# A change to a kernel

A Trainium2 kernel in raw Bass. Each change is traced through the code before it is run; then its result is given, and at the end why.

## The inputs

From the reference program:

~~~python
kernel_name = 'mk_adaln_d1_jaxref_r4_51b11c'
_drawn_inputs = setup_inputs
def setup_inputs(seed: int=0):
    np.random.seed(seed)
    _w = jnp.asarray
    def _L0_attn_setup():
        import jax, jax.numpy as jnp
        import numpy as np
        EMBED_DIM = 256
        NUM_HEADS = 16
        HEAD_DIM = EMBED_DIM // NUM_HEADS
        key = jax.random.key(seed)
        k1, k2, k3, k4 = jax.random.split(key, 4)
        B, S, D = (2, 512, EMBED_DIM)
        x = jax.random.normal(k1, (B, S, D), dtype=jnp.float32)
        xpos = jax.random.randint(k2, (B, S), 0, 512, dtype=jnp.int32)
        qkv_w = jax.random.normal(k3, (3 * D, D), dtype=jnp.float32) * D ** (-0.5)
        proj_w = jax.random.normal(k4, (D, D), dtype=jnp.float32) * D ** (-0.5)
        proj_b = jnp.zeros((D,), dtype=jnp.float32)
        return {'x': x, 'xpos': xpos, 'qkv_w': qkv_w, 'proj_w': proj_w, 'proj_b': proj_b}
    _L0_attn_in = _L0_attn_setup()
    def _L0_ffn_setup():
        import jax, jax.numpy as jnp
        import numpy as np
        B, T, D, H, R, N = (16, 256, 256, 64, 64, 8)
        key = jax.random.key(seed)
        ks = jax.random.split(key, 8)
        s = lambda k, shape, fan: jax.random.normal(k, shape, jnp.float32) / np.sqrt(fan)
        return {'x': jax.random.normal(ks[0], (B, T, D), jnp.float32), 'W_base': s(ks[1], (D, D), D), 'b_base': jnp.zeros((D,), jnp.float32), 'W_enc': s(ks[2], (N, D, H), D), 'b_enc': jnp.zeros((N, H), jnp.float32), 'W_dec': s(ks[3], (N, H, D), H), 'b_dec': jnp.zeros((N, D), jnp.float32), 'W_down': s(ks[4], (N, D, R), D), 'b_down': jnp.zeros((N, R), jnp.float32), 'W_up': s(ks[5], (N, R, D), R), 'b_up': jnp.zeros((N, D), jnp.float32), 'connected_idx': jnp.arange(N, dtype=jnp.int32)}
    _L0_ffn_in = _L0_ffn_setup()
    _L0_c = _w((lambda *s: np.random.randn(*s).astype(np.float32) * 0.05)(4, 256))
    _L0_wmod = _w((lambda *s: np.random.randn(*s).astype(np.float32) * 0.05)(256, 6 * 256) * 256 ** (-0.5))
    _d = {'L0_attn_x': _L0_attn_in['x'], 'L0_attn_xpos': _L0_attn_in['xpos'], 'L0_attn_qkv_w': _L0_attn_in['qkv_w'], 'L0_attn_proj_w': _L0_attn_in['proj_w'], 'L0_attn_proj_b': _L0_attn_in['proj_b'], 'L0_ffn_W_base': _L0_ffn_in['W_base'], 'L0_ffn_b_base': _L0_ffn_in['b_base'], 'L0_ffn_W_enc': _L0_ffn_in['W_enc'], 'L0_ffn_b_enc': _L0_ffn_in['b_enc'], 'L0_ffn_W_dec': _L0_ffn_in['W_dec'], 'L0_ffn_b_dec': _L0_ffn_in['b_dec'], 'L0_ffn_W_down': _L0_ffn_in['W_down'], 'L0_ffn_b_down': _L0_ffn_in['b_down'], 'L0_ffn_W_up': _L0_ffn_in['W_up'], 'L0_ffn_b_up': _L0_ffn_in['b_up'], 'L0_ffn_connected_idx': _L0_ffn_in['connected_idx'], 'L0_c': _L0_c, 'L0_wmod': _L0_wmod}
    _x0 = _d['L0_attn_x']
    _d['L0_attn_x'] = jax.random.normal(jax.random.fold_in(jax.random.key(seed), 1), (4, 1024, 256), dtype=_x0.dtype)
    del _x0
    return _d
def setup_inputs(seed=0):
    import zlib
    import numpy as np
    out = dict(_drawn_inputs(seed))
    spreads = {'L0_attn_proj_b': (0.0, 0.565),
     'L0_ffn_b_base': (0.0, 0.316),
     'L0_ffn_b_enc': (0.0, 0.1),
     'L0_ffn_b_dec': (0.0, 0.1),
     'L0_ffn_b_down': (0.0, 0.472),
     'L0_ffn_b_up': (0.0, 0.343)}
    factors = {'L0_attn_qkv_w': 2.818, 'L0_attn_proj_w': 2.766}
    for name, (base, spread) in spreads.items():
        noise = np.random.default_rng([zlib.crc32(name.encode()), seed]).standard_normal(out[name].shape)
        drawn = base * np.exp(spread * noise) if base else spread * noise
        out[name] = jnp.asarray(drawn.astype(out[name].dtype))
    for name, factor in factors.items():
        out[name] = (out[name] * factor).astype(out[name].dtype)
    return out
~~~

## The kernel

This version passes the check below. Parts that the changes do not touch are left out, as marked.

~~~python
from contextlib import ExitStack
import concourse.bass as bass
from concourse import mybir
F = mybir.dt.float32
R = mybir.dt.float32r
I32 = mybir.dt.int32
U32 = mybir.dt.uint32
ACT = mybir.ActivationFunctionType
ALU = mybir.AluOpType
AX = mybir.AxisListType
NB, T, D = 4, 1024, 256
NH, HD = 16, 16
NE, H = 8, 64
QC = 48
# ... lines 15 to 29 stand in the diff
    def emit(self, eng):
        seen = {}
        for after, fn, sem in self.ops:
            for s, n in after:
# ... lines 34 to 37 left out
            if sem is not None:
                ins.then_inc(sem, 1)
class Landing:
    def __init__(self, sem):
        self.sem, self.n = sem, 0
    def ev(self):
        return (self.sem, self.n)
def adaln_block(nc, x, wqkvT, wpT, pb, wbase, bbase, wenc, benc, bencc, wdec, wdecT, bdecT,
                wdown, bdown, wup, bup, cidx, cT, wmod, consts, out):
    ctx = ExitStack()
    with ctx:
        def sb(name, shape, dt=F):
            return ctx.enter_context(nc.sbuf_tensor(name, shape, dt))
        def sem(name):
            return ctx.enter_context(nc.semaphore(name))
        pM = ctx.enter_context(nc.psum_tensor("pM", [128, 2, 512], F))
        pE = ctx.enter_context(nc.psum_tensor("pE", [128, NEB, 512], F))
        pO = ctx.enter_context(nc.psum_tensor("pO", [128, 512], F))
        pX = ctx.enter_context(nc.psum_tensor("pX", [128, 5 - NEB, 512], F))
        modd = nc.dram_tensor("modd", [NB, 6 * D], F, kind="Internal").ap()
        QO = sb("QO", [128, 2, 4, T], R)
        KO = sb("KO", [128, 2, 4, T], R)
        V = sb("V", [128, 2, 8, NH, HD + 1])
        P = sb("P", [128, 2, 4, 512])
        hi = sb("hi", [128, T], R)
        lo = sb("lo", [128, T], R)
        osb = sb("osb", [128, 512])
        Atok = sb("Atok", [128, 8, D])
        xin = sb("xin", [128, 2, D])
        h1T = sb("h1T", [128, 2, T])
        h2T = sb("h2T", [128, 2, T])
        x2 = sb("x2", [128, 8, D])
        X = sb("X", [128, 8, D + 2])
# ... lines 71 to 76 left out
        wbg = sb("wbg", [128, 2, D])
# ... lines 78 to 84 left out
        bc = sb("bc", [128, 4, D])
        pbb = sb("pbb", [128, D])
        nbe = sb("nbe", [128, 512])
        cst = sb("cst", [128, 138])
        cT_s = sb("cT_s", [128, 2, NB])
# ... lines 90 to 98 stand in the diff
        nh = sb("nh", [128, 8])
        mx = sb("mx", [128, 2, 16, 2])
        mxc = sb("mxc", [128, 16])
        mhl = sb("mhl", [128, 2, 32])
        mh = sb("mh", [128, 16], R)
# ... lines 104 to 117 left out
        be = sb("be", [128, 4, 8])
        bec = sb("bec", [128, 4])
# ... lines 120 to 126 left out
        ident = cst[:, 0:128]
        bmask = cst[:, 128:130]
        iota8 = cst[0:1, 130:138]
        wmod_s = Hb[:, 0:6, :].rearrange("p a b -> p (a b)").rearrange("p (c n) -> p c n", c=2)
        wdT_s = Hb[:, 6:8, :]
        AT = Hb[:, 0:4, :].rearrange("p a b -> p (a b)").rearrange("p (c n) -> p c n", c=2)
        gt = Atok[0:NB, 0:4, :].rearrange("p (a b) n -> p a b n", a=2)
        modr = X[0:NB, :, :].rearrange("p a b -> p (a b)")
# ... lines 135 to 146 stand in the diff
                self.t, self.ev, self.held, self.at = t, None, False, 0
            def free(self, ev):
                self.ev, self.held = ev, False
        banks = [Bank(pX[:, i, :]) for i in range(5 - NEB)]
        spare = [Bank(pM[:, i, :]) for i in range(2)] + [Bank(pE[:, i, :]) for i in range(NEB)]
        turn = [0]
        use = {"banks": banks + spare}
        def grab():
            bk = min((x for x in use["banks"] if not x.held), key=lambda x: x.at)
            turn[0] += 1
# ... lines 157 to 171 stand in the diff
                dma("w0", wd[:, :, 0:D], wdec.rearrange("(c p) n -> p c n", p=128)),
                dma("w1", wdT_s, wdecT.rearrange("(c p) n -> p c n", p=128)),
                dma("w2", bec[:, :], bencc),
                dma("w3", bdT[:, :, :], bdecT.rearrange("(c p) n -> p c n", p=128)),
# ... lines 176 to 185 left out
        ev_nh = pool.do(lambda e: e.memset(nh[:, :], -0.5))
# ... lines 187 to 189 left out
        ev_pone = pool.do(lambda e: e.memset(pf, 1.0), ev_vone)
        for half in (0, 1):
            for slot in (0, 1):
                ev_kone = dma("kone", KO[64 * half + QC:64 * half + QM, slot, :, :].bitcast(F), pf, ev_pone)
        ev_po = dve.do(lambda e: e.memset(pO[:, :], 0.0))
        c8 = cT_s[:, :, :].rearrange("p a b -> p (a b)")
        e1 = act.do(lambda e: e.activation(sg[:, 0, :], c8, ACT.Exp, scale=-1.0), ev_cT)
# ... lines 197 to 282 stand in the diff
            for _ in range(n):
                while moving:
                    try:
                        next(moving[0])
                        break
                    except StopIteration:
                        moving.pop(0)
        e_done = {}
        def qk_group(b, o, w, half):
            def f():
                bk = grab()
                r0 = 256 * w + 128 * o
                for c in range(2):
                    a = mm(bk.t[:, :], wqkv_s[:, c, r0:r0 + 128], h1T[:, c, 512 * half:512 * half + 512],
                           ev_wqkv, *after(bk.ev), h1_ready[b][2 * half + 1], start=c == 0, stop=c == 1,
                           inc=c == 1)
                    if c == 0:
                        yield
# ... lines 301 to 329 stand in the diff
        def v_group(b, k):
            def f():
                bk = grab()
                for t in range(2):
                    for c in range(2):
                        tt = 2 * k + t
# ... lines 336 to 347 left out
        m_last = {}
        m_rows = {}
        mx_free = [None, None]
        def operand(buf, gi, j, rows, sl):
            base = 64 * (j % 2)
            return buf[base:base + rows, (gi // 2) % 2, 2 * (gi % 2) + j // 2, sl]
        def m_tile(i):
            hq, k = divmod(i, 32)
            gi, c = divmod(hq, 2)
            k, kh = divmod(k, 2)
# ... lines 358 to 376 stand in the diff
            bk = grab()
            gi, c = divmod(hq, 2)
# ... lines 379 to 393 stand in the diff
            gi, u = divmod(U, 16)
            c, kb = divmod(u, 8)
            s = e_count[0] % NEB
# ... lines 397 to 403 stand in the diff
            last["E"][s] = g
            exp_ev[U] = g
        def pv(U):
            gi, u = divmod(U, 16)
# ... lines 408 to 420 left out
        at_ev = {}
        def o_turn(U):
            bk = grab()
            gi, u = divmod(U, 16)
            c, b, g = u // 8, gi // 4, gi % 4
            for k in range(4):
                a = tr(bk.t[:, 128 * k:128 * k + 128], osb[:, 128 * k:128 * k + 128], ident,
                       last["osb_in"], *after(bk.ev), inc=k == 3)
            last["osb"] = a
            v = bk.t[:, :].rearrange("p (k j e) -> p k j e", k=4, j=4)
            a = dve.do(lambda e: e.reciprocal(rec[:, :, :], v[:, :, :, HD]), a)
# ... lines 432 to 441 stand in the diff
                c, th = k // 2, k % 2
                for t in range(4):
                    a = tr(bk.t[:, 128 * t:128 * t + 128], Atok[:, 4 * th + t, 128 * c:128 * c + 128], ident,
                           last["Atok"], *after(bk.ev), inc=t == 3)
                at_ev[(b, k)] = a
                a = act.do(lambda e: e.activation(AT[:, c, 512 * th:512 * th + 512], bk.t[:, :], ACT.Copy),
                           *after(a, st.get("Hread"), st.get("setup")))
                bk.free(a)
                st["AT"] = a
            return f
        def prep(b):
# ... lines 453 to 460 stand in the diff
                            *after(st["bc"], st["w"][4], st.get("proj")))
                a = pool.do(lambda e: e.tensor_tensor(bc[:, 0, :], pbb[:, :], bc[:, 0, :], ALU.mult), a,
                            st["w"][7])
                pool.do(lambda e: e.tensor_tensor(wbg[:, :, :], wb_s[:, :, :], gb, ALU.mult), st["w"][5],
                        *after(st.get("outmm")))
                for t in range(8):
                    st["x2"] = pool.do(lambda e, t=t: e.tensor_tensor(x2[:, t, :], x2[:, t, :], bc[:, 0, :],
                                                                      ALU.add), ev, a)
            return f
        def proj(b, k):
            def f():
                bk = grab()
                for t in range(2):
                    for c in range(2):
                        tt = 2 * k + t
                        a = mm(bk.t[:, 256 * t:256 * t + 256], AT[:, c, 128 * tt:128 * tt + 128], wpg[:, c, :],
                               st["AT"], st["x2"], *after(bk.ev), start=c == 0, stop=c == 1,
                               inc=c == 1 and t == 1)
                    if t == 0:
                        yield
                st["proj"] = a
                sl = x2[:, 2 * k:2 * k + 2, :]
                a = dve.do(lambda e: e.tensor_tensor(sl, bk.t[:, :].rearrange("p (t n) -> p t n", t=2), sl,
                                                     ALU.add), a)
# ... lines 485 to 501 stand in the diff
                evs = []
                for t in (2 * k, 2 * k + 1):
                    if t % 2:
# ... lines 505 to 511 stand in the diff
                        out=X[:, t, 0:D], in0=X[:, t, 0:D], scalar=rs2[:, 1, t:t + 1], in1=bc[:, 1, :],
                        op0=ALU.mult, op1=ALU.add), evs[i])
                st[("X", k)] = a
                for t in (2 * k, 2 * k + 1):
# ... lines 516 to 521 left out
        def x_turn(b, k):
            def f():
                bk = grab()
                c, th = k % 2, k // 2
                for t in range(4):
                    a = tr(bk.t[:, 128 * t:128 * t + 128], X[:, 4 * th + t, 128 * c:128 * c + 128], ident,
# ... lines 528 to 534 stand in the diff
        def enc(b, t):
            def f():
                bk = grab()
                for c in range(2):
                    a = mm(bk.t[:, :], h2T[:, c, 128 * t:128 * t + 128], wenc_s[:, c, :], st[("h2T", t // 4)],
                           st["w"][6], *after(bk.ev), start=c == 0, stop=c == 1, inc=c == 1)
                    if c == 0:
                        yield
                a = dve.do(lambda e: e.tensor_tensor(Hb[:, t, :], bk.t[:, :], nbe[:, :], ALU.max),
                           *after(a, st["nbe"], st["proj"], st.get("Hread")))
                bk.free(a)
                st["H"] = a
            return f
        def gram_c(b, p):
            def f():
                bk = grab()
                for t in range(8):
                    a = mm(bk.t[:, 0:D + 2], Hb[:, t, 128 * p:128 * p + 128], X[:, t, :], st["H"], *after(bk.ev),
                           st["xone"], start=t == 0, stop=t == 7, inc=t == 7)
                    if t in (1, 3, 5):
                        yield
                st["Xread"] = a
                a = dve.do(lambda e: e.tensor_tensor_reduce(junk[:, :], bk.t[:, 0:D + 2], wd[:, p, :], 1.0, 0.0,
                                                            ALU.mult, ALU.add, accC[:, p:p + 1]),
                           *after(a, st["wd"], st.get("junk"), st.get("acc_read")))
                bk.free(a)
                st["junk"] = a
            return f
        def gram_a(b, p):
            def f():
                bk = grab()
                for t in range(8):
                    a = mm(bk.t[:, 0:128], Hb[:, t, 128 * p:128 * p + 128], Hb[:, t, 128 * p:128 * p + 128],
                           st["H"], *after(bk.ev), start=t == 0, stop=t == 7, inc=t == 7)
                    if t == 3:
                        yield
                st["Hread"] = a
                a = dve.do(lambda e: e.tensor_tensor_reduce(junk[:, 0:128], bk.t[:, 0:128], ww[:, p, :], 1.0, 0.0,
                                                            ALU.mult, ALU.add, accA[:, p:p + 1]),
                           *after(a, st["ww"], st.get("junk"), st.get("acc_read")))
                bk.free(a)
                st["junk"] = a
# ... lines 577 to 618 left out
        def fetch(b):
            def f():
                vals = {}
                def dyn(place, dst, src, *evs):
                    if place not in places:
                        places[place] = Landing(sem("d_" + place))
                    p = places[place]
                    p.n += 16
                    sp.do(lambda e: e.dma_start(dst, src(vals["v"])).then_inc(p.sem, 16), *evs, inc=False)
# ... lines 628 to 645 left out
        def mid_mm(b, half):
            def f():
                bk = grab()
                for c in range(2):
                    a = mm(bk.t[0:H, :], wdn[:, c, :], h2T[:, c, 512 * half:512 * half + 512], st["sel"],
                           *after(bk.ev), start=c == 0, stop=c == 1, inc=c == 1)
                    if c == 0:
                        yield
                st["midmm"] = a
                a = act.do(lambda e: e.activation(mid[0:H, :], bk.t[0:H, :], ACT.Relu, bias=bdn[:, 0:1]),
                           *after(a, st.get("outmm")))
                bk.free(a)
# ... lines 658 to 672 stand in the diff
                    if t == 0:
                        yield
                st["outmm"] = a
                sl = x2[:, 2 * k:2 * k + 2, :]
                a = dve.do(lambda e: e.tensor_tensor(sl, bk.t[:, :].rearrange("p (t n) -> p t n", t=2), sl,
                                                     ALU.add), a)
                bk.free(a)
                st["x2_out"] = dma("out", out.rearrange("b (t p) d -> b p t d", p=128)[b, :, 2 * k:2 * k + 2, :],
                                   sl, a)
# ... lines 682 to 690 stand in the diff
                    a = mm(bk.t[:, 8 * c:8 * c + 8], wd[:, p, 128 * c:128 * c + 128], be[:, p, :], g,
                           st["w"][0], *after(bk.ev), start=p == 0, stop=p == 3, inc=p == 3)
            a = dve.do(lambda e: e.tensor_tensor(bT[:, :, :], bk.t[:, 0:16].rearrange("p (c n) -> p c n", c=2),
# ... lines 694 to 701 left out
        def setup_b():
# ... lines 703 to 738 left out
        def at(U, *fs):
            plan.setdefault(U, []).extend(fs)
        def ln1_at(b, k, U):
            at(U, ln1_load(b, k))
            at(U + 2, ln1_stats(b, k))
            at(U + 3, ln1_norm(b, k))
            at(U + 5, ln1_turn(b, k))
# ... lines 746 to 763 stand in the diff
                    at(B + u, enc(q, t))
                for p, (u, v) in enumerate(((27, 30), (31, 35), (36, 39), (40, 45))):
                    at(B + u, gram_c(q, p))
# ... lines 767 to 782 stand in the diff
                at(B + 33, qk_group(b + 1, 0, 0, 0))
                at(B + 34, qk_group(b + 1, 0, 0, 1))
                at(B + 42, qk_group(b + 1, 0, 1, 0))
                at(B + 43, qk_group(b + 1, 0, 1, 1))
# ... lines 787 to 803 stand in the diff
        def m_some(n):
            nonlocal m_next
            for _ in range(n):
# ... lines 807 to 820 stand in the diff
                while going:
                    try:
                        next(going[0])
                        break
                    except StopIteration:
                        going.pop(0)
        def pieces(fs):
            for f in fs:
                g = f()
# ... lines 830 to 847 stand in the diff
                    step()
            if U:
                pv(U - 1)
        pv(NU - 1)
        for bk, ev in zip(spare, last["M"] + last["E"]):
            bk.ev = ev
        use["banks"] = banks + spare
        o_turn(NU - 1)
        for U in sorted(k for k in plan if k >= NU):
# ... lines 857 to 863 stand in the diff
            sp.emit(e)
        @block.tensor
        def _(e):
            pe.emit(e)
        @block.vector
        def _(e):
            dve.emit(e)
        @block.scalar
        def _(e):
            act.emit(e)
        @block.gpsimd
        def _(e):
# ... lines 876 to 907 left out
~~~

## The check

Each version is built for the chip and then run in the instruction-level simulator with its race detector on. The run must end, and the outputs must be finite and agree with the reference within bounds. A version can fail by a data race, a semaphore race, a deadlock, NaN or inf, wrong values, a read of memory that it has not written, or a refusal by the build. The simulator fills memory that was never written with NaN and refuses most reads of bytes that still belong to an earlier tile.

## Change 1, to the kernel above

~~~diff
--- before.py
+++ after.py
@@ -15,15 +15,16 @@
 QM = QC + 2
 NEB = 3
 LA = 4
-MD = 1
-MV = 1
-MJ = 2
+LB = 10
+SLACK = 1.2
+SLIP = 0.3
 UB = 64
 EPS = 1e-5
 class Queue:
     def __init__(self, sem):
-        self.sem, self.n, self.ops = sem, 0, []
-    def do(self, fn, *after, inc=True):
+        self.sem, self.n, self.ops, self.work = sem, 0, [], 0.0
+    def do(self, fn, *after, inc=True, cost=0.25):
+        self.work += cost
         self.n += inc
         self.ops.append((after, fn, self.sem if inc else None))
         return (self.sem, self.n)
@@ -90,9 +91,9 @@
         sg = sb("sg", [128, 3, 2 * NB])
         modT = sb("modT", [128, 4, NB])
         ones = sb("ones", [128, 8])
-        st1 = sb("st1", [128, 2, 6])
-        mv1 = sb("mv1", [128, 2, 2])
-        rs1 = sb("rs1", [128, 2, 2])
+        st1 = sb("st1", [128, 4, 2, 6])
+        mv1 = sb("mv1", [128, 4, 2, 2])
+        rs1 = sb("rs1", [128, 4, 2, 2])
         st2 = sb("st2", [128, 8, 6])
         mv2 = sb("mv2", [128, 8, 2])
         rs2 = sb("rs2", [128, 2, 8])
@@ -135,12 +136,12 @@
         pe, act, dve, pool = (Queue(sem(n)) for n in ("s_pe", "s_act", "s_dve", "s_pool"))
         sp = Queue(None)
         places = {}
-        def dma(place, dst, src, *after):
+        def dma(place, dst, src, *after, q=None):
             if place not in places:
                 places[place] = Landing(sem("d_" + place))
             p = places[place]
             p.n += 16
-            sp.do(lambda e: e.dma_start(dst, src).then_inc(p.sem, 16), *after, inc=False)
+            (q or sp).do(lambda e: e.dma_start(dst, src).then_inc(p.sem, 16), *after, inc=False)
             return p.ev()
         class Bank:
             def __init__(self, t):
@@ -157,15 +158,75 @@
             bk.held, bk.at = True, turn[0]
             return bk
         def mm(outp, lhsT, rhs, *after, start=True, stop=True, inc=True, skip=False):
+            cost = rhs.shape[-1] / 2400 * (1 if rhs.dtype == R else 4 if outp.shape[0] > 32 else 1)
             return pe.do(lambda e: e.matmul(outp, lhsT, rhs, start=start, stop=stop,
-                                            skip_group_check=skip), *after, inc=inc)
+                                            skip_group_check=skip), *after, inc=inc, cost=cost)
         def tr(outp, in_, idn, *after, inc=True):
-            return pe.do(lambda e: e.transpose(outp, in_, idn), *after, inc=inc)
+            return pe.do(lambda e: e.transpose(outp, in_, idn), *after, inc=inc, cost=0.11)
+        x_tiles = x.rearrange("b (t p) d -> b p t d", p=128)
+        def after(*evs):
+            return [e for e in evs if e is not None]
+        st, last = {}, {}
+        h1_ready = [[None] * 4 for _ in range(NB)]
+        h1_read = [None]
+        xin_free = [None]
+        def tokens(b, k):
+            return xin[:, :, :] if b else x2[:, 2 * k:2 * k + 2, :]
+        def ln1_load(b, k):
+            def f():
+                last["xin", k] = dma(f"xin{b and 4 or k}", tokens(b, k), x_tiles[b, :, 2 * k:2 * k + 2, :],
+                                     *after(xin_free[0] if b else None))
+            return f
+        def ln1_stats(b, k):
+            def f():
+                x = tokens(b, k)
+                for t in range(2):
+                    a = dve.do(lambda e, t=t: e.bn_stats(st1[:, k, t, :], x[:, t, :]), last["xin", k])
+                    if t == 0:
+                        yield
+                for t in range(2):
+                    a = dve.do(lambda e, t=t: e.bn_aggr(mv1[:, k, t, :], st1[:, k, t, :]), a)
+                a = pool.do(lambda e: e.tensor_scalar(rs1[:, k, 0, :], mv1[:, k, :, 1], EPS, None, ALU.add), a,
+                            ev_nh)
+                last["rs1", k] = pool.do(lambda e: e.tensor_tensor(rs1[:, k, 1, :], rs1[:, k, 0, :], nh[:, 0:2],
+                                                                   ALU.pow), a)
+            return f
+        def ln1_norm(b, k):
+            def f():
+                x = tokens(b, k)
+                q = pool if b else dve
+                for t in range(2):
+                    last["xn", k] = q.do(lambda e, t=t: e.tensor_scalar(
+                        x[:, t, :], x[:, t, :], mv1[:, k, t, 0:1], rs1[:, k, 1, t:t + 1], ALU.subtract,
+                        ALU.mult), last["rs1", k])
+            return f
+        def ln1_turn(b, k):
+            def f():
+                x = tokens(b, k)
+                bk = grab()
+                for c in range(2):
+                    for t in range(2):
+                        a = tr(bk.t[:, 256 * c + 128 * t:256 * c + 128 * t + 128],
+                               x[:, t, 128 * c:128 * c + 128], ident, last["xn", k], ev_cst, *after(bk.ev),
+                               inc=c == 1 and t == 1)
+                if b:
+                    xin_free[0] = a
+                else:
+                    st["x2_read"] = a
+                for c in range(2):
+                    g = act.do(lambda e, c=c: e.activation(
+                        h1T[:, c, 256 * k:256 * k + 256], bk.t[:, 256 * c:256 * c + 256], ACT.Identity,
+                        bias=modT[:, c, b:b + 1], scale=modT[:, 2 + c, b:b + 1]),
+                        *after(a, ev_modT, h1_read[0]))
+                bk.free(g)
+                h1_ready[b][k] = g
+            return f
         ev_cst = dma("cst", cst[:, :], consts)
         ev_cT = dma("cT", cT_s[:, :, :], cT.rearrange("(c p) b -> p c b", p=128))
-        x_tiles = x.rearrange("b (t p) d -> b p t d", p=128)
-        ev_xin = dma("xin", xin[:, :, :], x_tiles[0, :, 0:2, :])
-        ev_wmod = dma("wmod", wmod_s, wmod.rearrange("(c p) n -> p c n", p=128))
+        wmod_c = wmod.rearrange("(c p) n -> p c n", p=128)
+        ev_wmod = [dma("wmod0", wmod_s[:, :, 0:512], wmod_c[:, :, 0:512])]
+        for k in range(4):
+            ln1_load(0, k)()
         ev_wqkv = dma("wqkv", wqkv_s[:, :, :], wqkvT.rearrange("(c p) n -> p c n", p=128))
         def load_ffn_weights():
             evs = [
@@ -197,86 +258,46 @@
         e2 = dve.do(lambda e: e.tensor_scalar(sg[:, 1, :], sg[:, 0, :], 1.0, None, ALU.add), e1)
         e3 = dve.do(lambda e: e.reciprocal(sg[:, 2, :], sg[:, 1, :]), e2)
         e4 = dve.do(lambda e: e.tensor_tensor(sg[:, 0, :], sg[:, 2, :], c8, ALU.mult), e3)
-        mod_ev = []
-        for j in range(3):
+        mod_ev = {}
+        def mod_mm(j):
             bk = grab()
             for c in range(2):
                 ev = mm(bk.t[0:NB, :], sg[:, 0, NB * c:NB * c + NB],
-                        wmod_s[:, c, 512 * j:512 * j + 512], e4, ev_wmod, start=c == 0, stop=c == 1,
-                        inc=c == 1)
-            mod_ev.append(act.do(lambda e, j=j, bk=bk: e.activation(modr[:, 512 * j:512 * j + 512],
-                                                                    bk.t[0:NB, :], ACT.Copy), ev))
-            bk.free(mod_ev[-1])
+                        wmod_s[:, c, 512 * j:512 * j + 512], e4, ev_wmod[min(j, 1)], *after(bk.ev),
+                        start=c == 0, stop=c == 1, inc=c == 1)
+            mod_ev[j] = act.do(lambda e: e.activation(modr[:, 512 * j:512 * j + 512], bk.t[0:NB, :],
+                                                      ACT.Copy), ev)
+            bk.free(mod_ev[j])
+        mod_mm(0)
         evc = dve.do(lambda e: e.tensor_scalar(modr[:, 256:512], modr[:, 256:512], 1.0, None, ALU.add), mod_ev[0])
-        evb = dve.do(lambda e: e.tensor_scalar(modr[:, 1024:1280], modr[:, 1024:1280], 1.0, None, ALU.add),
-                     mod_ev[2])
-        evg = []
-        for k, o in ((0, 512), (1, 1280)):
-            a = dve.do(lambda e, k=k, o=o: e.tensor_scalar(gt[:, k, 0, :], modr[:, o:o + 256], 0.0, 2.0,
-                                                           ALU.is_ge, ALU.mult), mod_ev[2])
-            a = dve.do(lambda e, k=k, o=o: e.scalar_tensor_tensor(
-                out=gt[:, k, 1, :], in0=modr[:, o:o + 256], scalar=-1.0, in1=modr[:, o:o + 256],
-                op0=ALU.mult, op1=ALU.max))
-            a = dve.do(lambda e, k=k: e.tensor_scalar(gt[:, k, 1, :], gt[:, k, 1, :], 0.25, None, ALU.max), a)
-            evg.append(dve.do(lambda e, k=k, o=o: e.scalar_tensor_tensor(
-                out=modr[:, o:o + 256], in0=gt[:, k, 0, :], scalar=-1.0, in1=gt[:, k, 1, :],
-                op0=ALU.add, op1=ALU.mult), a))
-        ev_modd = dma("modd", modd, modr[:, 0:6 * D], evc, evb, *evg)
         bk0 = grab()
         for k in range(4):
             evt = tr(bk0.t[:, NB * k:NB * k + NB], modr[:, 128 * k:128 * k + 128], ident[0:NB, 0:NB],
                      evc, ev_cst, inc=k == 3)
         ev_modT = dve.do(lambda e: e.tensor_copy(modT[:, :, :].rearrange("p a b -> p (a b)"), bk0.t[:, 0:16]), evt)
         bk0.free(ev_modT)
-        last = {"P": [ev_kone] * 2, "M": None, "pO": ev_po,
-                "hilo_in": None, "xin": ev_xin}
-        def after(*evs):
-            return [e for e in evs if e is not None]
-        h1_ready = [[None] * 4 for _ in range(NB)]
-        h1_read = [None]
-        xin_free = [None]
-        def ln1_load(b, k):
-            def f():
-                if (b, k) != (0, 0):
-                    last["xin"] = dma("xin", xin[:, :, :], x_tiles[b, :, 2 * k:2 * k + 2, :],
-                                      *after(xin_free[0]))
-            return f
-        def ln1_stats(b, k):
-            def f():
-                for t in range(2):
-                    a = dve.do(lambda e, t=t: e.bn_stats(st1[:, t, :], xin[:, t, :]), last["xin"])
-                    if t == 0:
-                        yield
-                for t in range(2):
-                    a = dve.do(lambda e, t=t: e.bn_aggr(mv1[:, t, :], st1[:, t, :]), a)
-                a = pool.do(lambda e: e.tensor_scalar(rs1[:, 0, :], mv1[:, :, 1], EPS, None, ALU.add), a, ev_pone)
-                a = pool.do(lambda e: e.tensor_tensor(rs1[:, 1, :], rs1[:, 0, :], nh[:, 0:2], ALU.pow), a)
-                last["rs1"] = a
-            return f
-        def ln1_norm(b, k):
-            def f():
-                for t in range(2):
-                    last["xn"] = pool.do(lambda e, t=t: e.tensor_scalar(
-                        xin[:, t, :], xin[:, t, :], mv1[:, t, 0:1], rs1[:, 1, t:t + 1], ALU.subtract,
-                        ALU.mult), last["rs1"])
-            return f
-        def ln1_turn(b, k):
-            def f():
-                bk = grab()
-                for c in range(2):
-                    for t in range(2):
-                        a = tr(bk.t[:, 256 * c + 128 * t:256 * c + 128 * t + 128],
-                               xin[:, t, 128 * c:128 * c + 128], ident, last["xn"], *after(bk.ev),
-                               inc=c == 1 and t == 1)
-                xin_free[0] = a
-                for c in range(2):
-                    g = act.do(lambda e, c=c: e.activation(
-                        h1T[:, c, 256 * k:256 * k + 256], bk.t[:, 256 * c:256 * c + 256], ACT.Identity,
-                        bias=modT[:, c, b:b + 1], scale=modT[:, 2 + c, b:b + 1]),
-                        *after(a, ev_modT, h1_read[0]))
-                bk.free(g)
-                h1_ready[b][k] = g
-            return f
+        def mod_rest():
+            mod_mm(1)
+            yield
+            mod_mm(2)
+            yield
+            evb = dve.do(lambda e: e.tensor_scalar(modr[:, 1024:1280], modr[:, 1024:1280], 1.0, None, ALU.add),
+                         mod_ev[2])
+            evg = []
+            for k, o in ((0, 512), (1, 1280)):
+                a = dve.do(lambda e, k=k, o=o: e.tensor_scalar(gt[:, k, 0, :], modr[:, o:o + 256], 0.0, 2.0,
+                                                               ALU.is_ge, ALU.mult), mod_ev[1], mod_ev[2])
+                a = dve.do(lambda e, k=k, o=o: e.scalar_tensor_tensor(
+                    out=gt[:, k, 1, :], in0=modr[:, o:o + 256], scalar=-1.0, in1=modr[:, o:o + 256],
+                    op0=ALU.mult, op1=ALU.max))
+                a = dve.do(lambda e, k=k: e.tensor_scalar(gt[:, k, 1, :], gt[:, k, 1, :], 0.25, None, ALU.max), a)
+                evg.append(dve.do(lambda e, k=k, o=o: e.scalar_tensor_tensor(
+                    out=modr[:, o:o + 256], in0=gt[:, k, 0, :], scalar=-1.0, in1=gt[:, k, 1, :],
+                    op0=ALU.add, op1=ALU.mult), a))
+            st["gt"] = evg[-1]
+            st["modd"] = dma("modd", modd, modr[:, 0:6 * D], evc, evb, *evg)
+        last.update({"P": [ev_kone] * 2, "M": None, "pO": ev_po,
+                "hilo_in": None})
         oct_ready = {}
         moving = []
         def move(n):
@@ -301,29 +322,35 @@
                 h1_read[0] = a
                 cs = slice(512 * half, 512 * half + 512)
                 sc = 0.25 if w == 0 else 1.0
-                a = act.do(lambda e: e.activation(hi[:, cs], bk.t[:, :], ACT.Copy, scale=sc),
+                hi_, lo_ = hi[:, :], lo[:, :]
+                if (b, o, w) == (0, 0, 1):
+                    hi_, lo_ = h2T[:, 0, :].bitcast(R), h2T[:, 1, :].bitcast(R)
+                else:
+                    assert half or not moving
+                a = act.do(lambda e: e.activation(hi_[:, cs], bk.t[:, :], ACT.Copy, scale=sc),
                            *after(a, last["hilo_in"]))
-                a = dve.do(lambda e: e.scalar_tensor_tensor(out=lo[:, cs], in0=bk.t[:, :], scalar=sc,
-                                                            in1=hi[:, cs].bitcast(F), op0=ALU.mult,
+                a = dve.do(lambda e: e.scalar_tensor_tensor(out=lo_[:, cs], in0=bk.t[:, :], scalar=sc,
+                                                            in1=hi_[:, cs].bitcast(F), op0=ALU.mult,
                                                             op1=ALU.subtract), a)
                 bk.free(a)
                 if half == 1:
                     slot = (2 * b + o) % 2
                     dst = KO if w else QO
-                    parts = (hi, lo, hi) if w else (hi, hi, lo)
+                    parts = (hi_, lo_, hi_) if w else (hi_, hi_, lo_)
                     n = 2 * b + o
                     evs = after(a, ev_kone, e_done.get(n - 2))
-                    def copies():
-                        for h in range(8):
+                    def copies(g):
+                        for h in range(4 * g, 4 * g + 4):
                             for r in range(3):
                                 p0 = 64 * (h % 2) + 16 * r
-                                ev = dma(f"op{w}{slot}", dst[p0:p0 + 16, slot, h // 2, :].bitcast(F),
-                                         parts[r][16 * h:16 * h + 16, :].bitcast(F), *evs)
-                                if h == 7 and r == 2:
-                                    last["hilo_in"] = ev
-                                    oct_ready[(n, w)] = ev
+                                ev = dma(f"op{w}{slot}{g}", dst[p0:p0 + 16, slot, h // 2, :].bitcast(F),
+                                         parts[r][16 * h:16 * h + 16, :].bitcast(F), *evs,
+                                         q=pool if n == 0 and w else sp)
                                 yield
-                    moving.append(copies())
+                        oct_ready[(2 * n + g, w)] = ev
+                        if g == 1:
+                            last["hilo_in"] = ev
+                    moving.extend((copies(0), copies(1)))
             return f
         v_ready = {}
         pv_done = {}
@@ -358,19 +385,18 @@
             j, qb = divmod(k, 4)
             s = i % 2
             q0 = 512 * c + 128 * qb
-            n = gi // 2
             a = mm(pM[:, s, :], operand(QO, gi, j, QC, slice(q0, q0 + 128)),
                    operand(KO, gi, j, QC, slice(512 * kh, 512 * kh + 512)), *after(last["M"][s]),
-                   oct_ready[(n, 0)], oct_ready[(n, 1)])
+                   oct_ready[(gi, 0)], oct_ready[(gi, 1)])
             g = dve.do(lambda e: e.tensor_reduce(mx[:, hq % 2, k:k + 1, kh], pM[:, s, :], AX.X, ALU.max,
-                                                 negate=True), *after(a, mx_free[hq % 2]))
+                                                 negate=True), *after(a, mx_free[hq % 2]), cost=0.62)
             last["M"][s] = g
             if i % 32 == 31:
                 v = mx[:, hq % 2, :, :]
                 a = dve.do(lambda e: e.tensor_tensor(mxc[:, :], v[:, :, 0], v[:, :, 1], ALU.min), g)
-                a = dve.do(lambda e: e.tensor_copy(mh[:, :], mxc[:, :]), a)
-                dve.do(lambda e: e.tensor_copy(mhl[:, hq % 2, 0:16], mh[:, :].bitcast(F)), a)
-                m_last[hq] = dve.do(lambda e: e.tensor_tensor(mhl[:, hq % 2, 16:32], mxc[:, :],
+                a = pool.do(lambda e: e.tensor_copy(mh[:, :], mxc[:, :]), a)
+                pool.do(lambda e: e.tensor_copy(mhl[:, hq % 2, 0:16], mh[:, :].bitcast(F)), a)
+                m_last[hq] = pool.do(lambda e: e.tensor_tensor(mhl[:, hq % 2, 16:32], mxc[:, :],
                                                               mh[:, :].bitcast(F), ALU.subtract), a)
                 mx_free[hq % 2] = m_last[hq]
         def m_turn(hq):
@@ -379,15 +405,14 @@
             a = tr(bk.t[0:32, 0:128], mhl[:, hq % 2, :], ident, m_last[hq], *after(bk.ev))
             mx_free[hq % 2] = a
             a = act.do(lambda e: e.activation(mT[:, hq % 2, :], bk.t[0:32, 0:128], ACT.Copy),
-                       *after(a, m_rows.get(hq - 2)))
+                       *after(a, *(m_rows.get((hq - 2, j)) for j in range(4))))
             bk.free(a)
-            for r in range(2):
-                for j in range(4):
+            for j in range(4):
+                for r in range(2):
                     p0 = 64 * (j % 2) + QC + r
                     dst = QO[p0:p0 + 1, (gi // 2) % 2, 2 * (gi % 2) + j // 2, 512 * c:512 * c + 512]
-                    ev = dma(f"m{hq % 2}", dst.rearrange("p (a b) -> p a b", a=4).bitcast(F),
+                    m_rows[(hq, j)] = dma(f"m{hq % 2}{j}", dst.rearrange("p (a b) -> p a b", a=4).bitcast(F),
                              mT[16 * r + 4 * j:16 * r + 4 * j + 4, hq % 2, :], a)
-            m_rows[hq] = ev
         e_count = [0]
         exp_ev = {}
         def e_tile(U, j):
@@ -397,7 +422,7 @@
             e_count[0] += 1
             a = mm(pE[:, s, :], operand(KO, gi, j, QM, slice(128 * kb, 128 * kb + 128)),
                    operand(QO, gi, j, QM, slice(512 * c, 512 * c + 512)),
-                   *after(m_rows[2 * gi + c], last["E"][s], oct_ready[(gi // 2, 0)], oct_ready[(gi // 2, 1)]))
+                   *after(m_rows[(2 * gi + c, j)], last["E"][s], oct_ready[(gi, 0)], oct_ready[(gi, 1)]))
             e_done[gi // 2] = a
             g = act.do(lambda e: e.activation(P[:, U % 2, j, :], pE[:, s, :], ACT.Exp),
                        *after(a, last["P"][U % 2]))
@@ -432,10 +457,9 @@
             dst = Atok[:, 4 * c:4 * c + 4, 64 * g:64 * g + 64].rearrange("p k (j e) -> p k j e", j=4)
             a = dve.do(lambda e: e.tensor_tensor(
                 dst, v[:, :, :, 0:HD], rec[:, :, :].unsqueeze(3).to_broadcast([128, 4, 4, HD]), ALU.mult),
-                *after(a, at_ev.get((b - 1, 3))))
+                *after(a, at_ev.get((b - 1, 3)), st["gt"]))
             bk.free(a)
             last["Atok"] = a
-        st = {}
         def at_turn(b, k):
             def f():
                 bk = grab()
@@ -453,8 +477,8 @@
             def f():
                 for k, o in enumerate((512, 768, 1024, 1280)):
                     st["bc"] = dma("bc", bc[:, k, :], modd[b:b + 1, o:o + 256].to_broadcast([128, 256]),
-                                   *after(ev_modd, st.get("bc_read")))
-                ev = dma("x2", x2[:, :, :], x_tiles[b], *after(st.get("x2_out")))
+                                   *after(st["modd"], st.get("bc_read")))
+                ev = dma("x2", x2[:, :, :], x_tiles[b], *after(st.get("x2_out"), st["x2_read"]))
                 ga = bc[:, 0:1, :].to_broadcast([128, 2, D])
                 gb = bc[:, 3:4, :].to_broadcast([128, 2, D])
                 a = pool.do(lambda e: e.tensor_tensor(wpg[:, :, :], wp_s[:, :, :], ga, ALU.mult),
@@ -485,17 +509,19 @@
                 bk.free(a)
                 for t in range(2):
                     yield
-                    st["st2"] = dve.do(lambda e, t=t: e.bn_stats(st2[:, 2 * k + t, :], x2[:, 2 * k + t, :]), a)
-            return f
-        def ln2_stats(b):
-            def f():
-                a = st["st2"]
-                for t in range(8):
-                    a2 = dve.do(lambda e, t=t: e.bn_aggr(mv2[:, t, :], st2[:, t, :]), a)
-                a = pool.do(lambda e: e.tensor_scalar(rs2[:, 0, :], mv2[:, :, 1], EPS, None, ALU.add), a2)
-                st["rs2"] = pool.do(lambda e: e.tensor_tensor(rs2[:, 1, :], rs2[:, 0, :], nh[:, :], ALU.pow), a)
-                if b == 0:
-                    st["xone"] = pool.do(lambda e: e.memset(X[:, :, D:D + 2], 1.0), ev_modd, evt)
+                    st[("st2", k)] = dve.do(lambda e, t=t: e.bn_stats(st2[:, 2 * k + t, :], x2[:, 2 * k + t, :]), a)
+            return f
+        def ln2_stats(b, k):
+            def f():
+                if (b, k) == (0, 0):
+                    st["xone"] = pool.do(lambda e: e.memset(X[:, :, D:D + 2], 1.0), st["modd"], evt)
+                t0 = 2 * k
+                for t in (t0, t0 + 1):
+                    a = dve.do(lambda e, t=t: e.bn_aggr(mv2[:, t, :], st2[:, t, :]), st[("st2", k)])
+                a = pool.do(lambda e: e.tensor_scalar(rs2[:, 0, t0:t0 + 2], mv2[:, t0:t0 + 2, 1], EPS, None,
+                                                      ALU.add), a)
+                st[("rs2", k)] = pool.do(lambda e: e.tensor_tensor(rs2[:, 1, t0:t0 + 2], rs2[:, 0, t0:t0 + 2],
+                                                                   nh[:, 0:2], ALU.pow), a)
             return f
         def ln2_norm(b, k):
             def f():
@@ -505,7 +531,7 @@
                         yield
                     evs.append(dve.do(lambda e, t=t: e.scalar_tensor_tensor(
                         out=X[:, t, 0:D], in0=x2[:, t, :], scalar=mv2[:, t, 0:1], in1=bc[:, 2, :],
-                        op0=ALU.subtract, op1=ALU.mult), *after(st["rs2"], st["bc"], st.get("Xread"), ev_modd, evt)))
+                        op0=ALU.subtract, op1=ALU.mult), *after(st[("rs2", k)], st["bc"], st.get("Xread"), st["modd"], evt)))
                 for i, t in enumerate((2 * k, 2 * k + 1)):
                     yield
                     a = dve.do(lambda e, t=t: e.scalar_tensor_tensor(
@@ -528,7 +554,7 @@
                            st[("X", 2 * th + t // 2)], *after(bk.ev), inc=t == 3)
                 a = act.do(lambda e: e.activation(h2T[:, c, 512 * th:512 * th + 512], bk.t[:, :], ACT.Identity,
                                                   accum_out=xbar[:, c, th:th + 1]),
-                           *after(a, st.get("outmm"), st.get("Lmm")))
+                           *after(a, st.get("outmm"), st.get("Lmm"), oct_ready[(1, 1)]))
                 bk.free(a)
                 st[("h2T", th)] = a
             return f
@@ -658,15 +684,23 @@
                 st["mid"] = a
                 st["relu"] = a
             return f
+        def out_base(k, t, bk):
+            tt = 2 * k + t
+            for c in range(2):
+                mm(bk.t[:, 256 * t:256 * t + 256], h2T[:, c, 128 * tt:128 * tt + 128], wbg[:, c, :],
+                   *after(bk.ev), st["x2"], start=c == 0, stop=False, inc=False)
+            return bk
+        def base_first():
+            for k in range(4):
+                st[("base", k)] = out_base(k, 0, grab())
         def out_mm(b, k):
             def f():
-                bk = grab()
+                bk = st.pop(("base", k), None) or out_base(k, 0, grab())
                 for t in range(2):
                     tt = 2 * k + t
                     o = bk.t[:, 256 * t:256 * t + 256]
-                    for c in range(2):
-                        mm(o, h2T[:, c, 128 * tt:128 * tt + 128], wbg[:, c, :], *after(bk.ev), st["x2"],
-                           start=c == 0, stop=False, inc=False)
+                    if t:
+                        out_base(k, 1, bk)
                     m0 = 128 * (tt % 4)
                     a = mm(o, mid[0:H + 1, m0:m0 + 128], wug[:, :], st["mid"], st["wug"], ev_mid1,
                            start=False, inc=t == 1)
@@ -682,9 +716,9 @@
             return f
         def setup_a():
             bk = grab()
-            a = dve.do(lambda e: e.memset(be[:, :, :], 0.0))
+            a = pool.do(lambda e: e.memset(be[:, :, :], 0.0))
             for p in range(4):
-                g = dve.do(lambda e, p=p: e.tensor_scalar(be[:, p, 2 * p:2 * p + 2], bmask, bec[:, p:p + 1],
+                g = pool.do(lambda e, p=p: e.tensor_scalar(be[:, p, 2 * p:2 * p + 2], bmask, bec[:, p:p + 1],
                                                           None, ALU.mult), a, st["w"][2], ev_cst)
             for c in range(2):
                 for p in range(4):
@@ -746,18 +780,27 @@
         for b in range(NB + 1):
             B = UB * b
             if b < NB:
-                at(B + 0, qk_group(b, 1, 0, 0))
-                at(B + 1, qk_group(b, 1, 0, 1))
-                at(B + 8, qk_group(b, 1, 1, 0))
-                at(B + 9, qk_group(b, 1, 1, 1))
+                d = 0
+                if b == 0:
+                    at(2, mod_rest)
+                    at(5, setup_a)
+                    at(7, setup_b)
+                    at(10, setup_c)
+                at(B + d, qk_group(b, 1, 0, 0))
+                at(B + d + 1, qk_group(b, 1, 0, 1))
+                at(B + d + 8, qk_group(b, 1, 1, 0))
+                at(B + d + 9, qk_group(b, 1, 1, 1))
             if b >= 1:
                 q = b - 1
-                at(B + 2, at_turn(q, 0), at_turn(q, 1), at_turn(q, 2), at_turn(q, 3))
+                at(B + 2, at_turn(q, 2), at_turn(q, 3))
                 for k, u in enumerate((3, 5, 6, 7)):
                     at(B + u, proj(q, k))
-                at(B + 10, ln2_stats(q))
+                    if q == NB - 1 and k:
+                        at(B + u, ln2_stats(q, k - 1), ln2_norm(q, k - 1))
                 for k in range(4):
-                    at(B + 11 + k + k // 2, ln2_norm(q, k))
+                    if q < NB - 1 or k == 3:
+                        at(B + 10 + k + k // 2, ln2_stats(q, k))
+                        at(B + 11 + k + k // 2, ln2_norm(q, k))
                 for k, u in enumerate((14, 14, 18, 18)):
                     at(B + u, x_turn(q, k))
                 for t, u in enumerate((17, 18, 19, 20, 21, 22, 23, 25)):
@@ -767,16 +810,16 @@
                     at(B + v, gram_a(q, p))
                 at(B + 47, select(q))
                 at(B + 48, fetch(q))
+                if q == NB - 1:
+                    at(B + 49, base_first)
                 for h in range(2):
                     at(B + 53 + 4 * h, mid_mm(q, h))
                     at(B + 54 + 4 * h, out_mm(q, 2 * h))
                     at(B + 55 + 4 * h, out_mm(q, 2 * h + 1))
             if b < NB:
+                at(B + 55, at_turn(b, 0))
+                at(B + 56, at_turn(b, 1))
                 at(B + 60, prep(b))
-            if b == 0:
-                at(2, setup_a)
-                at(4, setup_b)
-                at(6, setup_c)
             if b + 1 < NB:
                 for k in range(4):
                     ln1_at(b + 1, k, B + 10 + 5 * k)
@@ -787,17 +830,18 @@
                 for k, u in enumerate((49, 50, 51, 56)):
                     at(B + u, v_group(b + 1, k))
         for k in range(4):
-            for f in (ln1_load, ln1_stats, ln1_norm, ln1_turn):
-                for _ in f(0, k)() or ():
-                    pass
+            for _ in ln1_stats(0, k)():
+                pass
+        for k in range(4):
+            ln1_norm(0, k)()
+            ln1_turn(0, k)()
         for w in range(2):
             for half in range(2):
                 for _ in qk_group(0, 0, w, half)():
                     pass
-            move(99)
-        for k in range(4):
-            for _ in v_group(0, k)():
-                pass
+        moving[1], moving[2] = moving[2], moving[1]
+        move(48)
+        ev_wmod.append(dma("wmod1", wmod_s[:, :, 512:], wmod_c[:, :, 512:]))
         st["w"] = load_ffn_weights()
         n_m = 32 * 8 * NB
         m_next = 0
@@ -807,14 +851,6 @@
                 if m_next < n_m:
                     m_tile(m_next)
                     m_next += 1
-        last["M"] = [bk.ev for bk in spare[0:2]]
-        use["banks"] = banks + spare[2:]
-        m_some(32)
-        m_turn(0)
-        m_some(4 * LA)
-        NU = UB * NB
-        last["E"] = [bk.ev for bk in spare[2:]]
-        use["banks"] = banks
         going = []
         def step(n=1):
             for _ in range(n):
@@ -830,18 +866,33 @@
                 if g is not None:
                     yield from g
                     yield
+        last["M"] = [bk.ev for bk in spare[0:2]]
+        use["banks"] = banks + spare[2:]
+        going.append(pieces([v_group(0, 0), v_group(0, 1), v_group(0, 2), v_group(0, 3)]))
+        step(99)
+        m_some(32)
+        m_turn(0)
+        step(99)
+        NU = UB * NB
+        last["E"] = [bk.ev for bk in spare[2:]]
+        use["banks"] = banks
+        turned = 1
         for U in range(NU):
+            m_ready = m_next // 32
             going.append(pieces(plan.get(U, ())))
-            if (U + LA) % 8 == MD - 1 and U + LA >= 8:
-                turn_at = (U + LA) // 8
-            else:
-                turn_at = None
             for j in range(4):
                 e_tile(U, j)
-                m_some(1)
-                move(MV)
-                if j == MJ and turn_at is not None and turn_at < 2 * 4 * NB:
-                    m_turn(turn_at)
+                n = 4 * U + j + 1
+                lead = m_next - 32 - n
+                dve.work = max(dve.work, pe.work - SLACK)
+                pe.work = max(pe.work, dve.work - SLACK)
+                m_some(min(n // 2, 4 * LA) - lead)
+                if m_next - 32 - n < 4 * LB and dve.work < pe.work + SLIP:
+                    m_some(1)
+                move(1)
+                if j == 2 and turned < m_ready:
+                    m_turn(turned)
+                    turned += 1
                 if j == 1 and U % 8 == 1 and U > 1:
                     o_turn(U - 2)
                 else:
@@ -857,7 +908,7 @@
             going.append(pieces(plan[U]))
         while going:
             step()
-        sp.do(lambda e: None, st["x2_out"], ev_modd, inc=False)
+        sp.do(lambda e: None, st["x2_out"], st["modd"], inc=False)
         block = ctx.enter_context(nc.Block())
         @block.sync
         def _(e):
~~~

### Trace

1. The hunks in order.
 - Constants LB, SLACK, SLIP replace MD, MV, MJ; `Queue.do` gains `cost`.
 - `st1`, `mv1`, `rs1` gain a dimension of 4.
 - `dma` gains `q`, so an SDMA can be issued from `pool`.
 - LN1 helpers move up. Batch 0 uses `x2` as token buffer, semaphores `d_xin0..3`; later batches use `xin`, `d_xin4`.
 - `wmod` is loaded in two parts (`wmod0`, `wmod1`). Modulation parts 1 and 2 move to `mod_rest`, at U=2.
 - `qk_group` (0,0,w=1) stages in `h2T`; copies are split into two groups, semaphores `op{w}{slot}{g}`.
 - `m_tile` moves three small operations to Pool; `m_turn` uses semaphores `m{hq%2}{j}`.
 - `o_turn` waits for `st["gt"]`; `prep` waits for `st["x2_read"]`; LN2 becomes per-k.
 - `x_turn` waits for `oct_ready[(1,1)]`; `base_first`, the plan and the driver loop change.

2. Are dropped names still read? `ev_modd` becomes `st["modd"]` in prep, LN2 and the tail. `last["xin"]` becomes `last["xin", k]`. `last.update` retains earlier keys. `h2T` and `x2` are declared above. `ev_nh` is used inside `ln1_stats`, called after its definition. `ev_cst` is read by a closure only when called. `plan` calls `f()`; `mod_rest` is a generator, while `setup_a`, `base_first` and `ln1_norm` return None, which `pieces` tolerates. No NameError follows.

3. Batch-0 loads: `ln1_load(0,k)` evaluates `xin_free[0] if b else None`, so it has no wait. The place is `f"xin{b and 4 or k}"`: `xin0..xin3` once each. Later batches use `xin4`: load k waits for `xin_free`, the previous transpose, whose chain includes the previous landing. Batch 1 k=0 has `xin_free` None, since batch 0 does not set it, and nothing else used `xin`. Each increment has a predecessor observed through that chain. It closes.

4. `ln1_stats`: both `bn_stats` wait for the load. `bn_aggr` t=0 waits for the last `bn_stats`; its variable `a` becomes the first aggregate, which the second waits for. Pool waits for the second. With semaphore counts monotone on one engine queue, this covers both. `rs1` slot reuse across batches: DVE writes `mv1[:,k]` for b+1 while norm(b,k) is long finished, but is it ordered? Stats(b+1) waits for xin load, which waits for an `xin_free` transpose that waited for `last["xn"]`. For batch 1 k=0 there is no such wait: load has none. `mv1[:,0]` was read by DVE in batch 0 (`q = dve`), and batch 1's `bn_aggr` waits for its `bn_stats`, a later DVE count; `rs1[:,0]` is written by Pool after a DVE `bn_aggr` issued after that read. Pool waiting for a later DVE count orders it. Closed.

5. LN1 norm for batch 0 writes `x2` in place. `prep(0)` reloads `x2` at U=60, waiting for `st["x2_read"]`, the last transpose on PE (k=3); earlier transposes precede it in order. The DVE norms were waited for by those transposes. For q≥1 `x2_out` covers it. The reload is ordered.

6. wmod: `wmod_s` overlays `Hb[:,0:6]`. Per partition it is 2×1536 words. Part 0 covers columns 0:512 of each c; `ev_wmod[0]`. `mod_mm(0)` uses `ev_wmod[min(0,1)]`, columns 0:512. `wmod1` is issued before the plan runs, so `ev_wmod[1]` exists at U=2. `wdT_s` is Hb[:,6:8], disjoint. The first H or AT write over it is `AT` at U=55, Hb[:,0:4]. That activation waits for a, `Hread`, `st.get("setup")`. The wmod read by `mod_mm(2)` on PE precedes the transpose in `at_turn` on PE, whose event the activation waits for; PE matmuls complete in order per the Trainium skill's TensorE page. Closed.

7. `modr` overlays X[0:4]; `gt` overlays `Atok[0:4,0:4]`. Three parts are written by ACT into disjoint columns; `evc` and `evt` read part 0. `evb` reads 1024:1280 of part 2. `evg` k=0 reads 512:768, part 1; k=1 reads 1280:1536, part 2. The second operation has no wait, but the first on the same queue does wait. `modd` waits on evc, evb, evg. The first `o_turn` is at U=9, after U=2's pieces? `mod_rest` is the first piece list in `going`; four `e_tile` steps per U give about three or four pieces, and `mod_rest` needs three. At U=0 and 1 `qk_group(0,1,0,*)` adds a few. So `st["gt"]` exists long before U=9. `prep` at U=60 finds `st["modd"]`. Closed.

8. X as `modr`: LN2's ones memset waits `st["modd"]`, `evt`. `ln2_norm` waits the same. Does anything write X earlier? No printed line does.

9. Does the h2T staging collide? For (0,0,1) ACT writes `h2T[:,0]` as hi, DVE `h2T[:,1]` as lo. The copies complete with `oct_ready[(0,1)]` and `oct_ready[(1,1)]`. `x_turn` writes h2T after waiting `oct_ready[(1,1)]` only. That is semaphore `d_op001`-style group 1; group 0 is `oct_ready[(0,1)]`, on a different semaphore. Is group 0 ordered before h2T's write? PE e_tiles for gi=0 waited for `oct_ready[(0,1)]`, and `x_turn`'s transposes follow on PE, whose event ACT waits for. Ordered. h2T is F while the matmul for `h2T` reads F; the bitcast to R is only a view. ACT writing R into it is a rounded write of the same size.

10. The hi/lo buffers: (0,0,w=0) uses `hi`,`lo`; (0,0,1) uses h2T. `moving.extend` then has four generators: q-g0, q-g1, k-g0, k-g1; the swap gives q0,k0,q1,k1. The `assert half or not moving` fires only for half=0 outside (0,0,1): (0,0,0) half 0, `moving` empty. `move(48)`: 4×12=48 yields, but `next` 12 times yields, the 13th runs the tail and raises StopIteration, moving on within the same move iteration. After 48 yields, the last generator (k1) has given its 12th yield and has not run its tail. So `oct_ready[(1,1)]` and `last["hilo_in"]` for k1 are unset and `moving` still has one generator.

11. Does that break anything? `oct_ready[(0,*)]` and `(1,0)` are set: q1's tail ran when k1's first was pulled. `m_some(32)` handles hq=0, gi=0: needs (0,0),(0,1). The next m_tiles at gi=0, c=1, then gi=1 at m=64. In the U loop, `move(1)` occurs after the first e_tile and drains k1, setting (1,1). With U=0, j=0, `m_some(min(0,16)-lead)` has m_next=32, at most one extra tile. The assertion in `qk_group(0,1,0,0)` half 0 is reached by `step()` in j=1, after `move(1)` in j=0, so `moving` is then empty. Closed.

12. `last["hilo_in"]` subtlety: after k-g1's tail it names an `op` on the h2T copy, overwriting q-g1's event. The next writer of `hi`/`lo` is `qk_group(0,1,0,0)`, waiting for `hilo_in` = k g1 (`d_op101`, issued from Pool), whereas the readers of `hi`/`lo` were q-g0 and q-g1 copies on SP (`d_op000`, `d_op001`). Is there order from them? The ACT write waits for PE's qk matmul, which comes after gi=0 tiles on PE that waited `oct_ready[(0,0)]`, covering q-g0: hi partitions 0..63. q-g1 reads rows 64..127 and is `oct_ready[(1,0)]`, waited first by gi=1 m_tiles, at m=64. By U=0, m_next is 33ish. The pieces of qk half 0 are pulled at U=0, j=0 and j=1. So the PE matmul behind the ACT write has not waited `oct_ready[(1,0)]`.

13. Could another chain carry it? The k-g1 copies wait on `evs` = DVE event of `lo`, `ev_kone`: nothing of q-g1. They are issued from Pool, q-g1 from SP. `v_group` needs h1T, `wqkv_s` and its bank. m_turn(0) DMAs are on SP, but issue order is not completion order by the DMA page; `m_rows` waits cover `d_m0j` only. Does `wmod1` wait? No, and it is not consumed before U=2. ACT's `*after(a, last["hilo_in"])` therefore carries k-g1 but no wait for q-g1. `activation(hi[:, 0:512])` spans all 128 partitions and overwrites rows 64..127 that q-g1 DMAs read. The same holds for DVE's write of `lo`.

14. Can per-queue semantics save it? The DMA page says completion is not FIFO, and k-g1 completes on another queue. In time q-g1 is likely done, since m_some(32) runs many microseconds, but a race detector needs an order. The v_group lines left out read h1T and write V; they carry no printed q-g1 wait.

15. Remaining places. `mh` on Pool: the next DVE `mxc` write follows 32 tiles; the `mx_free` that hq+1's reduces wait for is that of the other parity: hq-1's. Pool reading `mxc` for hq in `mh`/`mhl` against DVE writing `mxc` for hq+1 has no direct wait; DVE would have to have seen Pool through m_turn(hq) → PE → a later DVE wait on PE. m_turn(hq) is placed in PE order soon after, before hq+1's last tile normally, so DVE's `g` carries it. `base_first` grabs four banks of pX's two; those at U≥NU (B=256) have spare banks. Closed as far as printed.

16. Weighing: step 12's overwritten `hilo_in` leaves DMA reads of `hi`/`lo` rows 64..127 unordered with the ACT and DVE overwrites. It sits in the first U turn on every schedule, and its form is a data race. The forecast is that the race detector stops there; an unseen chain is the only doubt.

Verdict before the run: it fails with a data race (chance of passing: 24 in 100).

### Result

The version failed with a data race.

~~~text
RaceCondition: Single-core race (core 0)
WRITE(hi) without proper synchronization with prior op READ(hi) that updates d_op001 to 32, but this WRITE only waited on d_op001 >= 0. The prior op is SDMA packets on HWDGE queue of SP (qSPDynamicHW) engines 0,1,2,3,4,5,6,7,8,9,10,11,12,13,14,15 (#25 on engine 0).
Prior Instruction I-80 :  SP DMACopy out=[dt.float32@QO_set+133120:[[8192, 16], [1, 1024]]] in=[dt.float32@hi_set+65536:[[1024, 16], [1, 1024]]] queue=qSPDynamicHW mode=Copy oob_is_err=True cce_op=AluOpType.bypass single_packet=False ant_dge_precooked=False  update:S[d_op001]+=16
Current Instruction I-10376 : ACT Activation wait:S[d_op101]>=192 out=[dt.float32r@hi_set:[[1024, 128], [1, 512]]] in=[dt.float32@pX_set:[[1024, 128], [1, 512]], 0, 0.25, 0] func=ActivationFunctionType.Copy  update:S[s_act]++1
~~~

## Trying a fix

Step 12 found this: I-80 is a q group-1 copy on `d_op001`, and I-10376 waits only for `d_op101`. The same slip elsewhere: `hilo_in` omits group 0, so w=1 overwrites rows 0 to 63 unguarded. Both groups' events must be kept, excluding copies staged in `h2T`.

~~~diff
--- before.py
+++ after.py
@@ -298,5 +298,5 @@
             st["modd"] = dma("modd", modd, modr[:, 0:6 * D], evc, evb, *evg)
         last.update({"P": [ev_kone] * 2, "M": None, "pO": ev_po,
-                "hilo_in": None})
+                "hilo_in": [None, None]})
         oct_ready = {}
         moving = []
@@ -329,5 +329,5 @@
                     assert half or not moving
                 a = act.do(lambda e: e.activation(hi_[:, cs], bk.t[:, :], ACT.Copy, scale=sc),
-                           *after(a, last["hilo_in"]))
+                           *after(a, *last["hilo_in"]))
                 a = dve.do(lambda e: e.scalar_tensor_tensor(out=lo_[:, cs], in0=bk.t[:, :], scalar=sc,
                                                             in1=hi_[:, cs].bitcast(F), op0=ALU.mult,
@@ -349,6 +349,6 @@
                                 yield
                         oct_ready[(2 * n + g, w)] = ev
-                        if g == 1:
-                            last["hilo_in"] = ev
+                        if (b, o, w) != (0, 0, 1):
+                            last["hilo_in"][g] = ev
                     moving.extend((copies(0), copies(1)))
             return f
~~~

Each write of `hi` now waits for 192 on both group semaphores of the last copies out of it, and the `lo` write follows through `a`. The copies are issued earlier with no dependence on that write, so no cycle arises; reuse of either semaphore follows `e_done`, whose PE queue waited for it. The host schedule is unchanged. The remaining doubt is a race that the first stop hid, perhaps in the Pool moves or left-out lines. Chance of passing: 77 in 100.

The patched version stopped with an error in the simulator.

~~~text
RuntimeError: Attempt to update semaphore #114 d_op100 but it's being used by a software dma
~~~

### A second try, on top of the first

The `hi` race is no longer reported; the run now stops on a second fault, likely one that the first hid. The message says that `d_op100`, semaphore 114, is in use by a software DMA when something else updates it. The name is w=1, slot 0, g=0. Change 1's `q=pool if n == 0 and w else sp` issues n=0's 12 copies from Pool. The slot is `(2 * b + o) % 2`, so it repeats at n=2, whose 12 copies go out from SP on the same `d_op100`. `d_op101` has the same mix. Each semaphore has to stay with one kind of queue. A separate place for the Pool copies supplies that and keeps them on Pool; no other printed line passes `q`.

~~~diff
--- before.py
+++ after.py
@@ -344,5 +344,5 @@
                             for r in range(3):
                                 p0 = 64 * (h % 2) + 16 * r
-                                ev = dma(f"op{w}{slot}{g}", dst[p0:p0 + 16, slot, h // 2, :].bitcast(F),
+                                ev = dma(f"op{w}{slot}{g}{'' if n or not w else 'p'}", dst[p0:p0 + 16, slot, h // 2, :].bitcast(F),
                                          parts[r][16 * h:16 * h + 16, :].bitcast(F), *evs,
                                          q=pool if n == 0 and w else sp)
~~~

The Pool copies get `d_op100p` and `d_op101p`, each reaching 192; SP alone updates `d_op100` and `d_op101`, from n=2 on. `oct_ready` stores the event itself, so every waiter follows the new semaphore, and `e_done` still orders the reuse of `KO`. The price is two more semaphores, and 114 in the message suggests room. A later race beyond this point remains the main doubt. Chance of passing: 77 in 100.

The patched version passed the check.

The check passes with both patches; the patched version was not run on a chip. It cures both faults and keeps the `h2T` staging, the split groups and the Pool issue. The first try is wrong that group 0 is unguarded and that both groups' events must be kept. Every copy out of `hi` and `lo` goes out on SP, group 0 before group 1, with 16 rows over the same 16 engines. Within one ring a later packet's write comes after an earlier packet's read, so the wait on group 1 already covers group 0's reads, and the added wait on group 0 is not needed. The first try's "Each write of `hi` now waits for 192" is false: the first writes meet `[None, None]`, and the counts of `d_op000` and `d_op001` reach 384 at n=2.

## Why change 1 failed

The deciding rule is that the write must be ordered after every read of its bytes. A wait on the reader's semaphore does that, and so does a wait on a later DMA over the same rings; the Pool copies that this write waited for run on other rings than the SP readers. The Trainium skill's DMA page says completion is not FIFO per issuing engine, and that nothing orders DMAs across engines. A chip could thus copy overwritten rows; how often is not run.

Before the change, all 24 copies shared one semaphore and one staging pair, so one `hilo_in` covered every reader.

The second rule comes from the second message: a semaphore used by a software DMA takes no update from another kind. Before the change, `dma` issued only from SP.

The trace in hindsight. Step 12 decided it, with 13 confirming.

Step 11 counts one call only: that call adds one tile, since `lead` is -1, and the next `m_some(1)` may add another, giving 33 or 34 at j=0; the write is emitted at j=1, after 35 or 36.

Step 9 is false in "`d_op001`-style group 1": with w=1, slot 0, g=1 the name is `d_op101`.

Step 13 is loose in "`m_rows` waits cover `d_m0j` only": these copies follow q-g1 on SP, so their waits also cover its reads on the engines that they use. Each moves four rows and so uses at most four of the 16 engines, and the reads on the rest stay unordered.

Step 14 rested on left-out `v_group` lines; the message's `d_op001 >= 0` settles that doubt.

The trace missed the semaphores shared by Pool and SP: step 1 notes that `dma` gains `q`, but no step follows `op100` or `op101` to its next use at n=2.

To carry over. When a change gives one iteration a different staging buffer or splits its copies over several semaphores, check that each buffer's reuse is still ordered after every DMA that reads that buffer, for example by a wait on that DMA's own semaphore or on a later DMA over the same rings. When it moves some copies to another issuing queue, check that no semaphore is then updated by both software and hardware DMAs.
